# A change to a kernel

A Trainium2 kernel in raw Bass. Each change is traced through the code before it is run; then its result is given, and at the end why.

## The inputs

From the reference program:

~~~python
kernel_name = 'mk_adaln_d1_jaxref_r8_28a4c7'
_drawn_inputs = setup_inputs
def setup_inputs(seed: int=0):
    np.random.seed(seed)
    _w = jnp.asarray
    def _L0_attn_setup():
        import jax, jax.numpy as jnp
        import numpy as np
        EMBED_DIM = 256
        NUM_HEADS = 16
        HEAD_DIM = EMBED_DIM // NUM_HEADS
        KV_C = 64
        Q_C = 192
        B, S = (2, 256)
        SCALE = 1.0 / np.sqrt(HEAD_DIM)
        key = jax.random.key(seed)
        ks = jax.random.split(key, 6)
        init = lambda k, shape: jax.random.normal(k, shape, dtype=jnp.float32) / np.sqrt(shape[1])
        return {'x': jax.random.normal(ks[0], (B, S, EMBED_DIM), dtype=jnp.float32), 'w_dq': init(ks[1], (Q_C, EMBED_DIM)), 'w_uq': init(ks[2], (NUM_HEADS * HEAD_DIM, Q_C)), 'w_dkv': init(ks[3], (KV_C, EMBED_DIM)), 'w_ukv': init(ks[4], (2 * NUM_HEADS * HEAD_DIM, KV_C)), 'w_out': init(ks[5], (EMBED_DIM, EMBED_DIM))}
    _L0_attn_in = _L0_attn_setup()
    def _L0_ffn_setup():
        import jax, jax.numpy as jnp
        import numpy as np
        H = 256
        key = jax.random.key(seed)
        ks = jax.random.split(key, 10)
        s = 1.0 / np.sqrt(H)
        x = jax.random.normal(ks[0], (4, 256, H), dtype=jnp.float32)
        Wg = jax.random.uniform(ks[1], (2, H), jnp.float32, -s, s)
        W0a = jax.random.uniform(ks[2], (2 * H, H), jnp.float32, -s, s)
        b0a = jax.random.uniform(ks[3], (2 * H,), jnp.float32, -s, s)
        W0b = jax.random.uniform(ks[4], (H, 2 * H), jnp.float32, -s, s)
        b0b = jax.random.uniform(ks[5], (H,), jnp.float32, -s, s)
        W1a = jax.random.uniform(ks[6], (2 * H, H), jnp.float32, -s, s)
        b1a = jax.random.uniform(ks[7], (2 * H,), jnp.float32, -s, s)
        W1b = jax.random.uniform(ks[8], (H, 2 * H), jnp.float32, -s, s)
        b1b = jax.random.uniform(ks[9], (H,), jnp.float32, -s, s)
        return {'x': x, 'Wg': Wg, 'W0a': W0a, 'b0a': b0a, 'W0b': W0b, 'b0b': b0b, 'W1a': W1a, 'b1a': b1a, 'W1b': W1b, 'b1b': b1b}
    _L0_ffn_in = _L0_ffn_setup()
    _L0_c = _w((lambda *s: np.random.randn(*s).astype(np.float32) * 0.05)(16, 256))
    _L0_wmod = _w((lambda *s: np.random.randn(*s).astype(np.float32) * 0.05)(256, 6 * 256) * 256 ** (-0.5))
    _d = {'L0_attn_x': _L0_attn_in['x'], 'L0_attn_w_dq': _L0_attn_in['w_dq'], 'L0_attn_w_uq': _L0_attn_in['w_uq'], 'L0_attn_w_dkv': _L0_attn_in['w_dkv'], 'L0_attn_w_ukv': _L0_attn_in['w_ukv'], 'L0_attn_w_out': _L0_attn_in['w_out'], 'L0_ffn_Wg': _L0_ffn_in['Wg'], 'L0_ffn_W0a': _L0_ffn_in['W0a'], 'L0_ffn_b0a': _L0_ffn_in['b0a'], 'L0_ffn_W0b': _L0_ffn_in['W0b'], 'L0_ffn_b0b': _L0_ffn_in['b0b'], 'L0_ffn_W1a': _L0_ffn_in['W1a'], 'L0_ffn_b1a': _L0_ffn_in['b1a'], 'L0_ffn_W1b': _L0_ffn_in['W1b'], 'L0_ffn_b1b': _L0_ffn_in['b1b'], 'L0_c': _L0_c, 'L0_wmod': _L0_wmod}
    _x0 = _d['L0_attn_x']
    _d['L0_attn_x'] = jax.random.normal(jax.random.fold_in(jax.random.key(seed), 1), (16, 256, 256), dtype=_x0.dtype)
    del _x0
    return _d
def setup_inputs(seed=0):
    import zlib
    import numpy as np
    out = dict(_drawn_inputs(seed))
    spreads = {}
    factors = {'L0_ffn_b0a': 8.0, 'L0_ffn_b0b': 8.0, 'L0_ffn_b1a': 8.0, 'L0_ffn_b1b': 8.0}
    for name, (base, spread) in spreads.items():
        noise = np.random.default_rng([zlib.crc32(name.encode()), seed]).standard_normal(out[name].shape)
        drawn = base * np.exp(spread * noise) if base else spread * noise
        out[name] = jnp.asarray(drawn.astype(out[name].dtype))
    for name, factor in factors.items():
        out[name] = (out[name] * factor).astype(out[name].dtype)
    return out
~~~

## The kernel

This version passes the check below. Parts that the changes do not touch are left out, as marked.

~~~python
from contextlib import ExitStack
import concourse.bass as bass
from concourse import mybir
ALU = mybir.AluOpType
ACT = mybir.ActivationFunctionType
AX_X = mybir.AxisListType.X
F32 = mybir.dt.float32
F32R = mybir.dt.float32r
BF16 = mybir.dt.bfloat16
I32 = mybir.dt.int32
P = 128
EPS = 1e-5
# ... lines 13 to 16 left out
def wait(eng, sem, value):
    if value > 0:
        eng.wait_ge(sem, value)
# ... lines 20 to 27 left out
def block_kernel(nc, x, w_dq, w_uqT, w_dkvT, w_ukT, w_uvT, w_outT, wgT, waT, wbT, ba, bb, cT, wmod, out):
    NB, S, D = x.shape
    QC = w_dq.shape[0]
    C = w_dkvT.shape[1]
    HD = 16
    NH = D // HD
    KT = D // P
    TT = S // P
    F = waT.shape[1]
    FT = F // P
    FE = FT // 2
    SCALE = float(HD) ** -0.5
    QROWS = QC // 2
    NSPLIT = len(SPLITS)
    R = NSPLIT * HD
    RM = R + 3
# ... lines 44 to 46 left out
    TOKENS = NB * S
    TS = 4 * P
    TJ = TS // P
    NT = TOKENS // TS + 1
    SLOTS = NT * TS
    ROW = 3 * D + 1
    ctx = ExitStack()
    def sb(name, shape, dt=F32):
        return ctx.enter_context(nc.sbuf_tensor(name, shape, dt))
    def psum(name):
        return ctx.enter_context(nc.psum_tensor(name, [P, 512], F32))
    def sem(name):
        return ctx.enter_context(nc.semaphore(name))
    with ctx:
        ps_s = ctx.enter_context(nc.psum_tensor("ps_s", [P, 1024], F32))
# ... lines 62 to 74 stand in the diff
        bias_b = sb("bias_b", [P, 2 * D])
        gelu_args = sb("gelu_args", [P, 2, FE + 1])
        relu_args = sb("relu_args", [P, 2, FE])
        ident = sb("ident", [P, P])
        ident_b = sb("ident_b", [P, P], BF16)
        past_b, future_b = sb("past_b", [P, P], BF16), sb("future_b", [P, P], BF16)
        below_b, ones_b = sb("below_b", [P, P], BF16), sb("ones_b", [P, P], BF16)
# ... lines 82 to 119 stand in the diff
        in_gap = sb("in_gap", [P, NT * TJ])
        tile_start, tile_bit, tile_second = sb("tile_start", [P, NT]), sb("tile_bit", [P, NT]), sb("tile_second", [P, NT])
        n_first = sb("n_first", [P, 1])
        second_bits, second_mask = sb("second_bits", [P, 1]), sb("second_mask", [P, 1], I32)
        row_of = [sb(f"row_of{i}", [P, TJ], I32) for i in range(2)]
# ... lines 125 to 130 stand in the diff
        cuts = [KT * 6 * D, KT * D, KT * 2 * C, D]
        at = [sum(cuts[:i]) for i in range(5)]
        wmod_raw = raw[:, at[0]:at[1]].rearrange("p (k f) -> p k f", k=KT)
        wout_raw = raw[:, at[1]:at[2]].rearrange("p (k f) -> p k f", k=KT)
        wdkv_raw = raw[:, at[2]:at[3]].rearrange("p (k f) -> p k f", k=KT)
        wuk_raw = raw[:, at[3]:at[4]]
        wa_raw = p1.rearrange("p h s -> p (h s)").rearrange("p (k f) -> p k f", k=KT)
        flat = [c[:].rearrange("p t w -> p (t w)") for c in comb]
        wb_raw = [oT[:], flat[0][:, 0:4 * D].rearrange("p (n d) -> p n d", d=D)]
        wdq_raw, wuq_raw, wuv_raw = z2[:], attn[:], rest_k[:, 0:D]
        wg_raw = rows[1][:, 0:2, :].rearrange("p r d -> p (r d)")
        cT_raw, c_silu = mx[:], mx_rest[:]
# ... lines 143 to 157 stand in the diff
            "ffn_in silu_ready mod_done mod_rows_ready mod_rows_stored modt_ready".split())
        wq_done, w_hi, w_lo, blank, ones_ready, consts_ready, tables_ready, tables_made = (sem(n) for n in
            "wq_done w_hi w_lo blank ones_ready consts_ready tables_ready tables_made".split())
        rows_in0, rows_in1, last_in0, last_in1, q_in0, q_in1, k_in0, k_in1, maxrows_in = (sem(n) for n in
            "rows_in0 rows_in1 last_in0 last_in1 q_in0 q_in1 k_in0 k_in1 maxrows_in".split())
        z1_ready, t1_done, h32_ready, h_hi_ready, h_lo_ready = (sem(n) for n in
# ... lines 164 to 166 left out
        ckv_done, ckv_hi_ready, ckv_ready, v_done, v_ready = (sem(n) for n in
            "ckv_done ckv_hi_ready ckv_ready v_done v_ready".split())
        s_done, max_done, max_split, mt_done = (sem(n) for n in "s_done max_done max_split mt_done".split())
        mt_ready, st_done, exp_done, pv_done, o_ready = (sem(n) for n in "mt_ready st_done exp_done pv_done o_ready".split())
        ot_done, rden_ready, attn_ready, at_done, a_hi_ready, a_lo_ready, op_done, gated_ready, x1_ready = (sem(n) for n in
            "ot_done rden_ready attn_ready at_done a_hi_ready a_lo_ready op_done gated_ready x1_ready".split())
        scaled_ready, g_ready, margin_ready, firsts_ready, count_ready, offset_ready, rank_done, pos_ready = (sem(n) for n in
            "scaled_ready g_ready margin_ready firsts_ready count_ready offset_ready rank_done pos_ready".split())
        number_ready, sorted0, sorted1, so_far_ready, fill_ready, filled = (sem(n) for n in
            "number_ready sorted0 sorted1 so_far_ready fill_ready filled".split())
        st1, mv1, ve1, rs1, st2, mv2, ve2, rs2 = (sem(n) for n in
# ... lines 178 to 191 stand in the diff
                  (wb[0][:, FE:FT, :], wb[1][:, FE:FT, :], wb_raw[1])]
# ... lines 193 to 199 stand in the diff
        TABLES = 7
        def pipeline(step):
# ... lines 202 to 207 left out
        def _(sp):
# ... lines 209 to 233 left out
            def load_last_gate(b):
                if b.off:
                    return
                if b.first:
                    sp.wait_ge(w_lo, ALL_SPLITS)
                wait(sp, put[b.pair], 32 * b.turn)
                for t in range(TT):
                    sp.dma_start(comb[b.pair][:, t, 2 * D:3 * D], rows_dram[b.n:b.n + 1, 3 * D:4 * D].to_broadcast([P, D])
                                 ).then_inc(last_in[b.pair], 16)
# ... lines 243 to 274 left out
            def rest_of_weights(b):
# ... lines 276 to 279 left out
                for k in range(2):
                    half = slice(k * F // 2, (k + 1) * F // 2)
                    if k == 1:
                        sp.wait_ge(consts_ready, CONSTS)
                    sp.dma_start(wb_raw[k], wbT[half, :].rearrange("(k p) f -> p k f", p=P)).then_inc(ffn_in, 16)
                sp.dma_start(wg_raw, wgT.rearrange("(o d) e -> o (d e)", o=1).to_broadcast([P, 2 * D])).then_inc(ffn_in, 16)
                sp.dma_start(bias_a[:], ba).then_inc(ffn_in, 16)
# ... lines 287 to 293 stand in the diff
                stack_k(at(1), 0)
                stack_q(at(1), 2)
                stack_k(at(1), 1)
# ... lines 297 to 315 stand in the diff
                pe.matmul(outp, left[0], right[0], start=start, stop=False, **kw)
                pe.matmul(outp, left[0], right[1], start=False, stop=False, **kw)
                return pe.matmul(outp, left[1], right[0], start=False, stop=stop, **kw)
            READERS = {
                "T1": ((h32_ready, 1, 1),), "Q": ((q1_ready, 1, 1), (qr_ready, 1, 1)), "CKV": ((ckv_ready, 1, 1),),
                "K": ((k1_ready, 1, 1), (kr_ready, 1, 1)), "V": ((v_ready, 1, 1),), "MT": ((mt_ready, 1, 1),),
                "PVa": ((o_ready, 2, 1),), "PVb": ((o_ready, 2, 2),), "OT0": ((attn_ready, 2, 1),), "OT1": ((attn_ready, 2, 2),),
                "AT": ((a_hi_ready, 1, 1), (a_lo_ready, 1, 1)), "OP": ((gated_ready, 1, 1),), "RANK": ((pos_ready, 1, 1),)}
            def bank_left(users):
                for user, b in users:
                    if not b.off:
                        for sem, a_batch, count in READERS[user]:
                            pe.wait_ge(sem, a_batch * b.n + count)
                        return
            def modulation():
                for w in range(2):
                    for f in range(KT):
                        block, col = w * KT + f, w * D + f * P
                        for k in range(KT):
                            mm = pe.matmul(ps_t[:, block * NB:(block + 1) * NB], wmod_raw[:, k, col:col + P],
# ... lines 336 to 340 left out
            def s_chunk(b, c):
# ... lines 342 to 355 left out
                for bank in range(2):
                    mm = masked(ps_s[:, bank * 512:(bank + 1) * 512], a_bank, width - P, future_b)
                mm.then_inc(s_done, 1)
            def st_chunk(b, c):
# ... lines 360 to 373 left out
                for bank in range(2):
                    mm = masked(ps_t[:, bank * 512:(bank + 1) * 512], a_bank, 0, past_b)
                mm.then_inc(st_done, 1)
            def values(b, g, *users):
                if b.off:
# ... lines 379 to 384 stand in the diff
                    h = 4 * g + n
                    dst = BANK[("PVa", "PVb")[g // 2]][32 * n:32 * n + HD + 1, (g % 2) * S:(g % 2 + 1) * S]
                    pe.matmul(dst, v[b.third][:, 0, h, :], p0[:, h, :], start=True, stop=False)
                    mm = pe.matmul(dst[:, P:S], v[b.third][:, 1, h, :], p1[:, h, :], start=False, stop=True)
                mm.then_inc(pv_done, 1)
            def turn_values(b, t, *users):
                if b.off:
                    return
                pe.wait_ge(o_ready, 2 * (b.n + 1))
                bank_left(users)
                for g in range(4):
                    mm = pe.transpose(BANK[f"OT{t}"][:, g * P:(g + 1) * P], oT[:, g, t * P:(t + 1) * P], ident[:])
                mm.then_inc(ot_done, 1)
            def turn(dst, src, done):
                for k in range(KT):
                    for t in range(TT):
                        mm = pe.transpose(dst[:, k * S + t * P:k * S + (t + 1) * P], src[:, t, k * P:(k + 1) * P], ident[:])
                mm.then_inc(done, 1)
            def turn_z1(b, *users):
                if b.off or b.first:
                    return
                pe.wait_ge(z1_ready, b.n + 1)
                bank_left(users)
                turn(BANK["T1"], z1, t1_done)
# ... lines 409 to 414 left out
            def turn_maxima(b, *users):
                if b.off:
                    return
                pe.wait_ge(max_split, 4 * (b.n + 1))
                bank_left(users)
                wait_alone(pe)
                for t in range(TT):
                    mm = pe.transpose(mt_out[:, t * P:(t + 1) * P], mx_parts[:, t, :, :].rearrange("p c h -> p (c h)"), ident_b[:])
                mm.then_inc(mt_done, 1)
# ... lines 424 to 477 left out
            def rank(b, *users):
                if b.off:
                    return
                pe.wait_ge(firsts_ready, b.n + 1)
                pe.wait_ge(count_ready, 2 * (b.n + 1))
                bank_left(users)
                pe.matmul(BANK["RANK"][:, 0:TT], below_b[:], firsts[:, TT * b.n:TT * b.n + TT], start=True, stop=False)
                pe.matmul(BANK["RANK"][:, 0:TT], ones_b[:], count[:, TT * b.n:TT * b.n + TT], start=False, stop=False)
                pe.matmul(BANK["RANK"][:, TT:TT + 1], ones_b[:], count[:, TT * (b.n + 1):TT * (b.n + 1) + 1], start=False, stop=True
                          ).then_inc(rank_done, 1)
# ... lines 488 to 491 left out
            for n in range(KT):
                for k in range(2):
                    mm = pe.matmul(ps_a[:, n * D:(n + 1) * D], wdq_raw[0:QROWS, k, n * P:(n + 1) * P], wuq_raw[0:QROWS, k, :],
# ... lines 495 to 501 left out
            for n, block in enumerate((2, 5, 3, 4)):
                for k in range(KT):
                    mm = pe.matmul(ps_s[0:NB, n * D:(n + 1) * D], c_silu[:, k, :], wmod_raw[:, k, block * D:(block + 1) * D],
                                   start=k == 0, stop=k == KT - 1)
            mm.then_inc(mod_done, 1)
            pe.wait_ge(w_lo, FRONT_SPLITS)
# ... lines 508 to 539 stand in the diff
            UP = (ps_o, ps_a, ps_b, ps_c)
# ... lines 541 to 550 stand in the diff
                pe.wait_ge(up_w_lo, i + 1)
                pe.wait_ge(g_hi_ready, i + 1)
                pe.wait_ge(g_lo_ready, i + 1)
                for n in range(FE):
                    if i:
                        pe.wait_ge(hid_ready, FE * (i - 1) + n + 1)
# ... lines 557 to 559 left out
                    for k in range(KT):
                        mm = product(UP[n][:], (up_w[0][:, k, cols], up_w[1][:, k, cols]), (g_hi[:, k, :], g_lo[:, k, :]),
# ... lines 562 to 569 stand in the diff
                    pe.wait_ge(hid_lo_ready, FE * i + n + 1)
                    for j in range(TJ):
                        tok = slice(j * P, (j + 1) * P)
                        mm = product(ps_s[:, j * D:(j + 1) * D], (hid_hi[:, n, tok], hid_lo[:, n, tok]),
                                     (down_w[0][:, n, :], down_w[1][:, n, :]), n == 0 and j % 2 == 0, n == FE - 1 and j % 2 == 1)
                        if n == FE - 1 and j % 2 == 1:
                            mm.then_inc(down_done, 1)
# ... lines 577 to 584 left out
        def _(act):
# ... lines 586 to 617 left out
            def h_high(b):
                if b.off:
                    return
                act.wait_ge(h32_ready, b.n + 1)
                wait(act, q_done, b.n)
                wait(act, ckv_done, b.n)
                act.activation(h_hi[:], h32[:], ACT.Copy).then_inc(h_hi_ready, 1)
            def attn_hi(b):
                if b.off:
                    return
                act.wait_ge(at_done, b.n + 1)
                wait(act, op_done, b.n)
                act.activation(a_hi[:].rearrange("p k s -> p (k s)"), BANK["AT"][:], ACT.Copy).then_inc(a_hi_ready, 1)
# ... lines 631 to 644 left out
            def k_first(b):
                first_part(b, BANK["K"], parts_k, k_done, kr_ready, k_in, k1_ready)
# ... lines 647 to 657 left out
            def v_copy(b):
                if b.off:
                    return
                act.wait_ge(v_done, b.n + 1)
                if b.n < 3:
                    act.wait_ge(blank, b.n + 2)
                wait(act, pv_done, 4 * (b.n - 2))
                act.activation(v[b.third][:, :, :, 0:HD], BANK["V"][:].rearrange("p (t h e) -> p t h e", t=TT, h=NH), ACT.Copy).then_inc(v_ready, 1)
            def maxima_rows(b):
                if b.off:
# ... lines 668 to 674 stand in the diff
                act.wait_ge(st_done, CH * b.n + c + 1)
                wait(act, pv_done, 4 * (b.n - 1) + (2, 1, 2, 4, 3, 4)[c])
                if b.first and c == 0:
                    act.wait_ge(w_lo, ALL_SPLITS)
# ... lines 679 to 705 stand in the diff
                return (mask >> i) & 1
            def up_weights(i):
                if i >= NT:
# ... lines 709 to 717 stand in the diff
                act.wait_ge(tg_done, i + 1)
                wait(act, up_done, FE * i)
                act.activation(g_hi[:].rearrange("p k s -> p (k s)"), ps_t[:], ACT.Copy).then_inc(g_hi_ready, 1)
            def gelu(i, n):
                act.wait_ge(up_done, FE * i + n + 1)
                wait(act, hid_lo_ready, FE * (i - 1) + n + 1)
                act.activation(hid[:, n, :], UP[n][:], ACT.Gelu, bias=gelu_args[:, bass.ds(expert(i), 1), n],
                               scale=gelu_args[:, bass.ds(expert(i), 1), FE]).then_inc(gelu_done, 1)
            def hidden_high(i, n):
                act.wait_ge(hid_ready, FE * i + n + 1)
                act.activation(hid_hi[:, n, :], hid[:, n, :], ACT.Copy).then_inc(hid_hi_ready, 1)
# ... lines 729 to 738 stand in the diff
                hidden_high(i, 2)
# ... lines 740 to 743 left out
        def _(dve):
# ... lines 745 to 763 left out
            def second_stats(b):
                if b.off:
                    return
                stats(b, 1, comb[b.pair][:, :, D:2 * D], x1_ready, b.n + 1)
# ... lines 768 to 819 left out
                    dve.tensor_copy(n_so_far[:], BANK["RANK"][:, TT:TT + 1]).then_inc(so_far_ready, 1)
                    dve.wait_ge(so_far_ready, 1)
                    dve.tensor_scalar(fill_slot[:], slot[:, 0:FILLS], n_so_far[:], None, ALU.add).then_inc(fill_ready, 1)
                dve.tensor_tensor(pos[b.pair][:], BANK["RANK"][:, 0:TT], offset[:], ALU.add).then_inc(pos_ready, 1)
# ... lines 824 to 883 left out
            def split_maxima(b):
# ... lines 885 to 890 left out
                dve.scalar_tensor_tensor(out=mx_rest[:], in0=mx[:], scalar=-1.0, in1=mx_parts[:, :, 0, :],
                                         op0=ALU.mult, op1=ALU.subtract).then_inc(max_split, 1)
                dve.wait_ge(max_split, 4 * b.n + 2)
                dve.tensor_copy(mx_parts[:, :, 1, :], mx_rest[:]).then_inc(max_split, 1)
                dve.wait_ge(max_split, 4 * b.n + 3)
                dve.tensor_tensor(mx_parts[:, :, 2, :], mx_rest[:], mx_parts[:, :, 1, :], ALU.subtract).then_inc(max_split, 1)
            def divide(b, t):
                if b.off:
                    return
                src = BANK[f"OT{t}"][:].rearrange("p (h e) -> p h e", h=NH)
                dve.wait_ge(ot_done, 2 * b.n + t + 1)
                dve.reciprocal(rden[:, t, :], src[:, :, HD]).then_inc(rden_ready, 1)
                dve.wait_ge(rden_ready, 2 * b.n + t + 1)
                wait(dve, at_done, b.n)
                dve.tensor_tensor(attn[:, t, :].rearrange("p (h e) -> p h e", h=NH), src[:, :, 0:HD],
                                  rden[:, t, :].unsqueeze(2).to_broadcast([P, NH, HD]), ALU.mult).then_inc(attn_ready, 1)
            def part_rest(b, src, parts, rest, done, part_ready, rest_ready, third_ready):
# ... lines 908 to 922 left out
                dve.tensor_tensor(a_lo[:].rearrange("p k s -> p (k s)"), BANK["AT"][:], a_hi[:].rearrange("p k s -> p (k s)").bitcast(F32),
                                  ALU.subtract).then_inc(a_lo_ready, 1)
# ... lines 925 to 932 left out
                    ins = dve.tensor_tensor(gated[:, t, :], BANK["OP"][:, t * D:(t + 1) * D], rows[b.pair][:, 0, :], ALU.mult)
                ins.then_inc(gated_ready, 1)
            def ckv_low(b):
# ... lines 936 to 938 left out
                dve.tensor_tensor(ckv[C:2 * C, :], BANK["CKV"][C:2 * C, 0:S], ckv[C:2 * C, :].bitcast(F32), ALU.subtract).then_inc(ckv_ready, 1)
            def later_stats(b):
                if not b.first:
                    first_stats(b)
            def later_normalise(b):
                if not b.first:
                    normalise(b)
            def step(at):
                row_max(at(2), 0)
                ckv_low(at(1))
                divide(at(4), 0)
# ... lines 950 to 969 stand in the diff
            UP = (ps_o, ps_a, ps_b, ps_c)
            dve.wait_ge(total_done, 1)
            dve.tensor_copy(n_first[:], ps_o[:, 0:1]).then_inc(total_ready, 1)
# ... lines 973 to 981 left out
            dve.scalar_tensor_tensor(out=in_gap[:], in0=slot[:], scalar=n_first[:], in1=gap[:], op0=ALU.is_ge, op1=ALU.mult).then_inc(gap_ready, 1)
            dve.wait_ge(mask_ready, 1)
            mask = dve.value_load(second_mask[0:1, 0:1], min_val=0, max_val=(1 << NT) - 1)
            def expert(i):
                return (mask >> i) & 1
            def up_weights(i):
                if i >= NT:
# ... lines 989 to 997 stand in the diff
                dve.wait_ge(g_hi_ready, i + 1)
                dve.tensor_tensor(g_lo[:].rearrange("p k s -> p (k s)"), ps_t[:], g_hi[:].rearrange("p k s -> p (k s)").bitcast(F32), ALU.subtract
                                  ).then_inc(g_lo_ready, 1)
            def target_rows(i):
                if i >= NT:
# ... lines 1003 to 1011 stand in the diff
                                         op0=ALU.add, op1=ALU.max).then_inc(hid_ready, 1)
# ... lines 1013 to 1043 stand in the diff
                return pool.affine_select(out=dst, in_=dst, compare_op=ALU.is_ge, fill=fill, base=base,
                                          pattern=[[steps, P]], channel_multiplier=by_row)
            pool.memset(ident[:], 0.0).then_inc(consts_ready, 1)
# ... lines 1047 to 1061 left out
            def inverse_deviation(b, n):
                if b.off:
                    return
                ve, rs = ln_ve[n], ln_rs[n]
                s_ve, s_rs, used = ((ve1, rs1, z1_ready), (ve2, rs2, g_ready))[n]
                pool.wait_ge(s_ve, b.n + 1)
                wait(pool, used, b.n)
                pool.tensor_tensor(rs[:], ve[:], neg_half[:], ALU.pow).then_inc(s_rs, 1)
            def add_attn(b):
                if b.off:
                    return
                pool.wait_ge(gated_ready, b.n + 1)
                wait(pool, put[b.pair], 32 * b.turn)
                if b.n < 2:
                    pool.wait_ge(mod_rows_stored, 16)
                    pool.wait_ge(w_lo, ALL_SPLITS)
                wait_alone(pool)
                pool.tensor_tensor(comb[b.pair][:, :, D:2 * D], gated[:], xs[:, slots_of(b), :], ALU.add).then_inc(x1_ready, 1)
            def number_rows(b):
                if b.off:
                    return
                wait(pool, put[b.pair], 32 * b.turn)
                if b.n < 2:
                    pool.wait_ge(mod_rows_stored, 16)
                    pool.wait_ge(w_lo, ALL_SPLITS)
                pool.iota(comb[b.pair][:, :, ROW - 1].bitcast(I32), [[P, TT]], base=S * b.n, channel_multiplier=1).then_inc(number_ready, 1)
# ... lines 1088 to 1107 left out
            def h_low(b):
                if b.off:
                    return
                pool.wait_ge(h_hi_ready, b.n + 1)
                pool.tensor_tensor(h_lo[:], h32[:], h_hi[:].bitcast(F32), ALU.subtract).then_inc(h_lo_ready, 1)
# ... lines 1113 to 1138 left out
            pool.tensor_copy(tile_start[:], ints[:, 0:NT]).then_inc(tables_made, 1)
            for i in range(NT):
                ins = pool.memset(tile_bit[:, i:i + 1], float(1 << i))
            ins.then_inc(tables_made, 1)
            def later_inverse(b):
# ... lines 1144 to 1164 stand in the diff
                pool.wait_ge(out_ready, 2 * i + q + 1)
# ... lines 1166 to 1178 stand in the diff
    import concourse.bacc as bacc
    from concourse.bass_utils import run_bass_kernel_spmd
# ... lines 1181 to 1200 left out
~~~

## The check

Each version is built for the chip and then run in the instruction-level simulator with its race detector on. The run must end, and the outputs must be finite and agree with the reference within bounds. A version can fail by a data race, a semaphore race, a deadlock, NaN or inf, wrong values, a read of memory that it has not written, or a refusal by the build. The simulator fills memory that was never written with NaN and refuses most reads of bytes that still belong to an earlier tile.

## Change 1, to the kernel above

~~~diff
--- before.py
+++ after.py
@@ -62,13 +62,6 @@
         ps_t = ctx.enter_context(nc.psum_tensor("ps_t", [P, 1024], F32))
         ps_o = psum("ps_o")
         ps_a, ps_b, ps_c = psum("ps_a"), psum("ps_b"), psum("ps_c")
-        XR = 8
-        xs = sb("xs", [P, XR * TT, D])
-        wq = [sb(f"wq{i}", [P, KT, D], F32R) for i in range(2)]
-        wdkv = [sb(f"wdkv{i}", [P, KT, 2 * C], F32R) for i in range(2)]
-        wuk = [sb(f"wuk{i}", [P, D], F32R) for i in range(2)]
-        wuv = [sb(f"wuv{i}", [P, D], F32R) for i in range(2)]
-        wout = [sb(f"wout{i}", [P, KT, D], F32R) for i in range(2)]
         wa = [sb(f"wa{i}", [P, KT, F], F32R) for i in range(2)]
         wb = [sb(f"wb{i}", [P, FT, D], F32R) for i in range(2)]
         bias_a = sb("bias_a", [P, FT])
@@ -82,38 +75,12 @@
         neg_half = sb("neg_half", [P, TT])
         modT = sb("modT", [P, NB, 4])
         choice_w = sb("choice_w", [P, D])
-        z1 = sb("z1", [P, TT, D])
-        h32 = sb("h32", [P, KT, S])
-        h_hi, h_lo = sb("h_hi", [P, KT, S], F32R), sb("h_lo", [P, KT, S], F32R)
-        parts_q, parts_k = sb("parts_q", [P, 3, KT * S], BF16), sb("parts_k", [P, 3, KT * S], BF16)
-        rest_q, rest_k = sb("rest_q", [P, KT * S]), sb("rest_k", [P, KT * S])
-        ckv = sb("ckv", [P, S], F32R)
-        v = [sb(f"v{i}", [P, TT, NH, HD + 1]) for i in range(3)]
-        mx = sb("mx", [P, TT, NH])
-        mx_parts = sb("mx_parts", [P, TT, 3, NH], BF16)
-        mx_rest = sb("mx_rest", [P, TT, NH])
-        mx_rows = sb("mx_rows", [3 * NH, S], BF16)
-        p_all = sb("p_all", [P, 2 * TJ * ROW])
-        p0 = p_all[:, 0:NH * S].rearrange("p (h s) -> p h s", h=NH)
-        p1 = p_all[:, NH * S:NH * S + NH * P].rearrange("p (h s) -> p h s", h=NH)
-        oT = sb("oT", [P, 4, S])
-        rden = sb("rden", [P, TT, NH])
-        attn = sb("attn", [P, TT, D])
-        a_hi, a_lo = sb("a_hi", [P, KT, S], F32R), sb("a_lo", [P, KT, S], F32R)
-        z2 = sb("z2", [P, TT, D])
-        gated = z2
-        rows = [sb(f"rows{i}", [P, 3, D]) for i in range(2)]
-        comb = [sb(f"comb{i}", [P, TT, ROW]) for i in range(2)]
         margin = sb("margin", [P, TT])
         firsts = sb("firsts", [P, NB * TT], BF16)
         count = sb("count", [P, NB * TT + 1], BF16)
         from_end = sb("from_end", [P, NB * TT])
         offset = sb("offset", [P, TT])
         pos = [sb(f"pos{i}", [P, TT], I32) for i in range(2)]
-        ln_st = [sb(f"ln_st{i}", [P, TT, 6]) for i in range(2)]
-        ln_mv = [sb(f"ln_mv{i}", [P, TT, 2]) for i in range(2)]
-        ln_ve = [sb(f"ln_ve{i}", [P, TT]) for i in range(2)]
-        ln_rs = [sb(f"ln_rs{i}", [P, TT]) for i in range(2)]
         ints = sb("ints", [P, NT * TJ], I32)
         slot = sb("slot", [P, NT * TJ])
         gap = sb("gap", [P, NT * TJ])
@@ -125,6 +92,43 @@
         n_so_far = sb("n_so_far", [P, 1])
         FILLS = (TS + S) // P
         fill_slot = sb("fill_slot", [P, FILLS], I32)
+        attention = ctx.enter_context(ExitStack())
+        def early(name, shape, dt=F32):
+            return attention.enter_context(nc.sbuf_tensor(name, shape, dt))
+        XR = 8
+        qs, ks = ([early(f"{side}{i}", [RM, NH, S], BF16) for i in range(3)] for side in ("qs", "ks"))
+        xs = early("xs", [P, XR * TT, D])
+        wq = [early(f"wq{i}", [P, KT, D], F32R) for i in range(2)]
+        wdkv = [early(f"wdkv{i}", [P, KT, 2 * C], F32R) for i in range(2)]
+        wuk = [early(f"wuk{i}", [P, D], F32R) for i in range(2)]
+        wuv = [early(f"wuv{i}", [P, D], F32R) for i in range(2)]
+        wout = [early(f"wout{i}", [P, KT, D], F32R) for i in range(2)]
+        z1 = early("z1", [P, TT, D])
+        h32 = early("h32", [P, KT, S])
+        h_hi, h_lo = early("h_hi", [P, KT, S], F32R), early("h_lo", [P, KT, S], F32R)
+        parts_q, parts_k = early("parts_q", [P, 3, KT * S], BF16), early("parts_k", [P, 3, KT * S], BF16)
+        rest_q, rest_k = early("rest_q", [P, KT * S]), early("rest_k", [P, KT * S])
+        ckv = early("ckv", [P, S], F32R)
+        v = [early(f"v{i}", [P, TT, NH, HD + 1]) for i in range(3)]
+        mx = early("mx", [P, TT, NH])
+        mx_parts = early("mx_parts", [P, TT, 3, NH], BF16)
+        mx_rest = early("mx_rest", [P, TT, NH])
+        mx_rows = early("mx_rows", [3 * NH, S], BF16)
+        p_all = early("p_all", [P, NH * (S + P)])
+        p0 = p_all[:, 0:NH * S].rearrange("p (h s) -> p h s", h=NH)
+        p1 = p_all[:, NH * S:].rearrange("p (h s) -> p h s", h=NH)
+        oT = early("oT", [P, 4, S])
+        rden = early("rden", [P, TT, NH])
+        attn = early("attn", [P, TT, D])
+        a_hi, a_lo = early("a_hi", [P, KT, S], F32R), early("a_lo", [P, KT, S], F32R)
+        z2 = early("z2", [P, TT, D])
+        gated = z2
+        rows = [early(f"rows{i}", [P, 3, D]) for i in range(2)]
+        comb = [early(f"comb{i}", [P, TT, ROW]) for i in range(2)]
+        ln_st = [early(f"ln_st{i}", [P, TT, 6]) for i in range(2)]
+        ln_mv = [early(f"ln_mv{i}", [P, TT, 2]) for i in range(2)]
+        ln_ve = [early(f"ln_ve{i}", [P, TT]) for i in range(2)]
+        ln_rs = [early(f"ln_rs{i}", [P, TT]) for i in range(2)]
         rows_dram = nc.dram_tensor("mod_rows_scratch", (NB, 4 * D), F32, kind="Internal").ap()
         sorted_dram = nc.dram_tensor("sorted_scratch", (SLOTS, ROW), F32, kind="Internal").ap()
         raw = p_all[:]
@@ -143,15 +147,14 @@
         past, future, below = (flat[0][:, 4 * D + i * P:4 * D + (i + 1) * P] for i in range(3))
         mod_rows = flat[1][0:NB, 0:4 * D].rearrange("p (r d) -> p r d", d=D)
         sign = flat[1][0:NB, 4 * D:6 * D].rearrange("p (r d) -> p r d", d=D)
-        with ExitStack() as attention:
-            qs, ks = ([attention.enter_context(nc.sbuf_tensor(f"{side}{i}", [RM, NH, S], BF16)) for i in range(3)]
-                      for side in ("qs", "ks"))
+        attention.close()
+        TILES = 6
         up_w = [sb(f"up_w{i}", [P, KT, FE * P], F32R) for i in range(2)]
         down_w = [sb(f"down_w{i}", [P, FE, D], F32R) for i in range(2)]
         hid_hi, hid_lo = sb("hid_hi", [P, FE, TS], F32R), sb("hid_lo", [P, FE, TS], F32R)
         hid = sb("hid", [P, FE, TS])
         g_hi, g_lo = sb("g_hi", [P, KT, TS], F32R), sb("g_lo", [P, KT, TS], F32R)
-        tile_rows = [p_all[:, i * TJ * ROW:(i + 1) * TJ * ROW].rearrange("p (j w) -> p j w", w=ROW) for i in range(2)]
+        tile_rows = [sb(f"tile_rows{i}", [P, TJ, ROW]) for i in range(TILES)]
         x_in0, x_in1, weights_in, mod_in, mod_rest_in = (sem(n) for n in
             "x_in0 x_in1 weights_in mod_in mod_rest_in".split())
         ffn_in, silu_ready, mod_done, mod_rows_ready, mod_rows_stored, modt_ready = (sem(n) for n in
@@ -178,14 +181,14 @@
             "st1 mv1 ve1 rs1 st2 mv2 ve2 rs2".split())
         total_done, total_ready, bits_ready, mask_ready, gap_ready = (sem(n) for n in
             "total_done total_ready bits_ready mask_ready gap_ready".split())
-        tile_in0, tile_in1, tg_done, g_hi_ready, g_lo_ready, up_w_hi, up_w_lo, down_w_hi, down_w_lo = (sem(n) for n in
-            "tile_in0 tile_in1 tg_done g_hi_ready g_lo_ready up_w_hi up_w_lo down_w_hi down_w_lo".split())
+        tg_done, g_hi_ready, g_lo_ready, up_w_hi, up_w_lo, down_w_ready = (sem(n) for n in
+            "tg_done g_hi_ready g_lo_ready up_w_hi up_w_lo down_w_ready".split())
         up_done, gelu_done, hid_ready, hid_hi_ready, hid_lo_ready, down_part, down_done = (sem(n) for n in
             "up_done gelu_done hid_ready hid_hi_ready hid_lo_ready down_part down_done".split())
-        y_ready, y_gated, out_ready, row_of_ready, out_stored = (sem(n) for n in
-            "y_ready y_gated out_ready row_of_ready out_stored".split())
+        y_ready, y_gated, out_ready, row_of_ready = (sem(n) for n in "y_ready y_gated out_ready row_of_ready".split())
+        g_in, rest_in, out_stored = ([sem(f"{n}{i}") for i in range(TILES)] for n in ("g_in", "rest_in", "out_stored"))
         x_in, rows_in, last_in, put = (x_in0, x_in1), (rows_in0, rows_in1), (last_in0, last_in1), (sorted0, sorted1)
-        q_in, k_in, tile_in = (q_in0, q_in1), (k_in0, k_in1), (tile_in0, tile_in1)
+        q_in, k_in = (q_in0, q_in1), (k_in0, k_in1)
         splits = [(wdkv[0][:], wdkv[1][:], wdkv_raw), (wuk[0][:], wuk[1][:], wuk_raw), (wuv[0][:], wuv[1][:], wuv_raw),
                   (wq[0][:], wq[1][:], ps_a[:].rearrange("p (k f) -> p k f", k=KT)), (wout[0][:], wout[1][:], wout_raw),
                   (wa[0][:], wa[1][:], wa_raw), (wb[0][:, 0:FE, :], wb[1][:, 0:FE, :], wb_raw[0]),
@@ -193,7 +196,7 @@
         FRONT_SPLITS, BACK_SPLITS, ALL_SPLITS = 4, 5, len(splits)
         ST = ((1, 0, 8), (0, 0, 4), (0, 4, 4), (1, 8, 8), (0, 8, 4), (0, 12, 4))
         ST_OF_GROUP = (2, 3, 5, 6)
-        BANK = dict(T1=ps_c, Q=ps_b, CKV=ps_o, K=ps_c, V=ps_b, MT=ps_a, OT0=ps_a, OT1=ps_c, AT=ps_a, OP=ps_a, RANK=ps_c,
+        BANK = dict(T1=ps_c, Q=ps_b, CKV=ps_o, K=ps_c, V=ps_b, MT=ps_o, OT0=ps_a, OT1=ps_c, AT=ps_a, OP=ps_a, RANK=ps_c,
                     PVa=ps_o, PVb=ps_b)
         LAGS = 5
         CONSTS = 13
@@ -287,7 +290,6 @@
                 sp.dma_start(bias_b[:], bb.to_broadcast([P, 2 * D])).then_inc(ffn_in, 16)
             def step(at):
                 load_maxima(at(3))
-                load_last_gate(at(4))
                 rest_of_weights(at(0))
                 stack_q(at(1), 0)
                 stack_q(at(1), 1)
@@ -297,19 +299,28 @@
                 stack_k(at(1), 2)
                 store_mod_rows(at(1))
                 load_rows(at(3))
+                load_last_gate(at(4))
                 prefetch_x(at(-2))
             pipeline(step)
-            def load_tile(i):
+            def tile_source(i):
+                return sorted_dram[i * TS:(i + 1) * TS, :].rearrange("(j p) w -> p j w", p=P)
+            def load_g(i):
                 if i >= NT:
                     return
-                wait(sp, out_stored, 16 * TJ * (i - 1))
-                sp.dma_start(tile_rows[i % 2], sorted_dram[i * TS:(i + 1) * TS, :].rearrange("(j p) w -> p j w", p=P)
-                             ).then_inc(tile_in[i % 2], 16)
+                k = i % TILES
+                wait(sp, out_stored[k], 16 * TJ * (i // TILES))
+                sp.dma_start(tile_rows[k][:, :, 0:D], tile_source(i)[:, :, 0:D]).then_inc(g_in[k], 16)
+            def load_rest(i):
+                k = i % TILES
+                sp.dma_start(tile_rows[k][:, :, D:ROW], tile_source(i)[:, :, D:ROW]).then_inc(rest_in[k], 16)
             for n in range(2):
                 sp.wait_ge(put[n], 16 * NB)
+            load_g(0)
             for i in range(NT):
-                load_tile(i)
-            sp.wait_ge(out_stored, 16 * TJ * NT)
+                load_g(i + 1)
+                load_rest(i)
+            for i in range(NT - TILES, NT):
+                sp.wait_ge(out_stored[i % TILES], 16 * TJ * (i // TILES + 1))
         @block.tensor
         def _(pe):
             def product(outp, left, right, start, stop, **kw):
@@ -379,6 +390,7 @@
                     return
                 if g == 0:
                     pe.wait_ge(v_ready, b.n + 1)
+                    pe.wait_ge(mt_ready, b.n + 1)
                 pe.wait_ge(exp_done, CH * b.n + ST_OF_GROUP[g])
                 bank_left(users)
                 for n in range(4):
@@ -508,32 +520,32 @@
             def step(at):
                 s_chunk(at(2), 0)
                 compress(at(1), ("PVa", at(4)), ("CKV", at(2)))
-                turn_values(at(4), 0, ("MT", at(3)), ("OP", at(5)))
-                turn_values(at(4), 1, ("T1", at(1)), ("RANK", at(6)))
+                turn_values(at(4), 0, ("OP", at(5)))
+                turn_values(at(4), 1, ("RANK", at(6)), ("T1", at(1)), ("K", at(2)))
+                turn_maxima(at(3), ("PVa", at(4)), ("MT", at(4)))
                 project_q(at(1), ("PVb", at(4)), ("V", at(2)))
-                st_chunk(at(3), 0)
                 s_chunk(at(2), 1)
                 expand_k(at(1), ("OT1", at(4)), ("T1", at(1)))
-                st_chunk(at(3), 1)
+                st_chunk(at(3), 0)
                 turn_attn(at(4), ("OT0", at(4)))
                 s_chunk(at(2), 2)
-                st_chunk(at(3), 2)
+                st_chunk(at(3), 1)
                 expand_v(at(1), ("Q", at(1)))
                 s_chunk(at(2), 3)
+                st_chunk(at(3), 2)
+                turn_z1(at(0), ("K", at(1)))
+                project_out(at(4), ("AT", at(4)))
+                s_chunk(at(2), 4)
                 st_chunk(at(3), 3)
                 values(at(3), 0, ("CKV", at(1)), ("PVa", at(4)))
-                project_out(at(4), ("AT", at(4)))
-                s_chunk(at(2), 4)
+                rank(at(5), ("T1", at(0)), ("K", at(1)), ("OT1", at(4)), ("RANK", at(6)))
+                s_chunk(at(2), 5)
                 st_chunk(at(3), 4)
                 values(at(3), 1)
-                rank(at(5), ("K", at(1)), ("OT1", at(4)), ("RANK", at(6)))
-                s_chunk(at(2), 5)
                 st_chunk(at(3), 5)
-                turn_z1(at(0), ("RANK", at(5)), ("K", at(1)))
                 values(at(3), 2, ("V", at(1)), ("PVb", at(4)))
                 values(at(3), 3)
-                turn_maxima(at(2), ("OP", at(4)), ("MT", at(3)))
-            mt_out = BANK["MT"][0:3 * NH, 0:P].bitcast(BF16)
+            mt_out = BANK["MT"][0:3 * NH, S:S + P].bitcast(BF16)
             pipeline(step)
             pe.wait_ge(pos_ready, NB)
             pe.matmul(ps_o[:, 0:1], ones_b[:], count[:, NB * TT:NB * TT + 1], start=True, stop=True).then_inc(total_done, 1)
@@ -541,10 +553,10 @@
             def turn_tile(i):
                 if i >= NT:
                     return
-                pe.wait_ge(tile_in[i % 2], 16 * (i // 2 + 1))
+                pe.wait_ge(g_in[i % TILES], 16 * (i // TILES + 1))
                 for k in range(KT):
                     for j in range(TJ):
-                        mm = pe.transpose(ps_t[:, k * TS + j * P:k * TS + (j + 1) * P], tile_rows[i % 2][:, j, k * P:(k + 1) * P], ident[:])
+                        mm = pe.transpose(ps_t[:, k * TS + j * P:k * TS + (j + 1) * P], tile_rows[i % TILES][:, j, k * P:(k + 1) * P], ident[:])
                 mm.then_inc(tg_done, 1)
             def up(i):
                 pe.wait_ge(up_w_hi, i + 1)
@@ -562,8 +574,7 @@
                                      k == 0, k == KT - 1)
                     mm.then_inc(up_done, 1)
             def down(i):
-                pe.wait_ge(down_w_hi, i + 1)
-                pe.wait_ge(down_w_lo, i + 1)
+                pe.wait_ge(down_w_ready, 2 * (i + 1))
                 wait(pe, y_ready, 2 * i)
                 for n in range(FE):
                     pe.wait_ge(hid_hi_ready, FE * i + n + 1)
@@ -668,7 +679,7 @@
                     return
                 act.wait_ge(mt_done, b.n + 1)
                 wait(act, maxrows_in, 16 * b.n)
-                act.activation(mx_rows[:], BANK["MT"][0:3 * NH, 0:P].bitcast(BF16), ACT.Copy).then_inc(mt_ready, 1)
+                act.activation(mx_rows[:], BANK["MT"][0:3 * NH, S:S + P].bitcast(BF16), ACT.Copy).then_inc(mt_ready, 1)
             def exponentials(b, c):
                 if b.off:
                     return
@@ -679,27 +690,28 @@
                 tile, h0, n = ST[c]
                 act.activation((p0, p1)[tile][:, h0:h0 + n, :], ps_t[:].rearrange("p (h s) -> p h s", h=n), ACT.Exp, scale=SCALE).then_inc(exp_done, 1)
             def step(at):
-                maxima_rows(at(3))
                 values_copy(at(4), 1)
                 ckv_hi(at(1))
+                maxima_rows(at(3))
                 q_first(at(1))
+                k_first(at(1))
                 exponentials(at(3), 0)
                 q_second(at(1))
-                k_first(at(1))
+                attn_hi(at(4))
                 exponentials(at(3), 1)
-                attn_hi(at(4))
                 k_second(at(1))
+                v_copy(at(1))
                 exponentials(at(3), 2)
-                v_copy(at(1))
+                modulate(at(0))
+                h_high(at(0))
                 exponentials(at(3), 3)
                 exponentials(at(3), 4)
                 values_copy(at(3), 0)
                 exponentials(at(3), 5)
-                modulate(at(0))
-                h_high(at(0))
                 rest_of_weights(at(1))
             pipeline(step)
             UP = (ps_o, ps_a, ps_b, ps_c)
+            act.activation(hid[:, 0, 0:1], gelu_args[:, 0, 0:1], ACT.Gelu)
             act.wait_ge(mask_ready, 1)
             mask = act.value_load(second_mask[0:1, 0:1], min_val=0, max_val=(1 << NT) - 1)
             def expert(i):
@@ -709,9 +721,9 @@
                     return
                 wait(act, up_done, FE * i)
                 act.activation(up_w[0][:], wa[0][:, :, bass.ds(expert(i) * (FE * P), FE * P)], ACT.Copy).then_inc(up_w_hi, 1)
-            def down_weights(i):
+            def down_weights(i, part):
                 wait(act, down_done, 2 * i)
-                act.activation(down_w[0][:], wb[0][:, bass.ds(expert(i) * FE, FE), :], ACT.Copy).then_inc(down_w_hi, 1)
+                act.activation(down_w[part][:], wb[part][:, bass.ds(expert(i) * FE, FE), :], ACT.Copy).then_inc(down_w_ready, 1)
             def tile_high(i):
                 if i >= NT:
                     return
@@ -729,10 +741,11 @@
             up_weights(0)
             tile_high(0)
             for i in range(NT):
-                down_weights(i)
+                down_weights(i, 0)
                 gelu(i, 0)
                 gelu(i, 1)
                 hidden_high(i, 0)
+                down_weights(i, 1)
                 gelu(i, 2)
                 hidden_high(i, 1)
                 gelu(i, 3)
@@ -950,20 +963,20 @@
                 divide(at(4), 1)
                 q_rest(at(1))
                 row_max(at(2), 1)
+                later_stats(at(0))
                 k_rest(at(1))
+                later_normalise(at(0))
                 row_max(at(2), 2)
                 attn_low(at(4))
+                second_stats(at(5))
                 row_max(at(2), 3)
-                later_stats(at(0))
+                modulate_2(at(5))
+                choose_expert(at(5))
                 row_max(at(2), 4)
                 gate_attn(at(4))
                 place(at(5))
-                later_normalise(at(0))
                 row_max(at(2), 5)
                 split_maxima(at(2))
-                second_stats(at(4))
-                modulate_2(at(4))
-                choose_expert(at(4))
                 rest_of_modulation(at(0))
                 rest_of_weights(at(1))
             pipeline(step)
@@ -989,9 +1002,6 @@
                     return
                 wait(dve, up_done, FE * i)
                 dve.tensor_copy(up_w[1][:], wa[1][:, :, bass.ds(expert(i) * (FE * P), FE * P)]).then_inc(up_w_lo, 1)
-            def down_weights(i):
-                wait(dve, down_done, 2 * i)
-                dve.tensor_copy(down_w[1][:], wb[1][:, bass.ds(expert(i) * FE, FE), :]).then_inc(down_w_lo, 1)
             def tile_low(i):
                 if i >= NT:
                     return
@@ -1003,9 +1013,11 @@
                     return
                 if i == 0:
                     dve.wait_ge(gap_ready, 2)
-                dve.wait_ge(tile_in[i % 2], 16 * (i // 2 + 1))
+                dve.wait_ge(rest_in[i % TILES], 16 * (i // TILES + 1))
+                if i >= 2:
+                    dve.wait_ge(out_stored[(i - 2) % TILES], 16 * TJ * ((i - 2) // TILES + 1))
                 dve.scalar_tensor_tensor(out=row_of[i % 2][:], in0=in_gap[:, TJ * i:TJ * i + TJ], scalar=float(NO_ROW),
-                                         in1=tile_rows[i % 2][:, :, ROW - 1].bitcast(I32), op0=ALU.mult, op1=ALU.max).then_inc(row_of_ready, 1)
+                                         in1=tile_rows[i % TILES][:, :, ROW - 1].bitcast(I32), op0=ALU.mult, op1=ALU.max).then_inc(row_of_ready, 1)
             def hidden(i, n):
                 dve.wait_ge(gelu_done, FE * i + n + 1)
                 dve.scalar_tensor_tensor(out=hid[:, n, :], in0=UP[n][:], scalar=relu_args[:, bass.ds(expert(i), 1), n], in1=hid[:, n, :],
@@ -1013,31 +1025,42 @@
             def hidden_low(i, n):
                 dve.wait_ge(hid_hi_ready, FE * i + n + 1)
                 dve.tensor_tensor(hid_lo[:, n, :], hid[:, n, :], hid_hi[:, n, :].bitcast(F32), ALU.subtract).then_inc(hid_lo_ready, 1)
-            def add_bias(i):
+            def half_rows(i, q):
+                return tile_rows[i % TILES][:, 2 * q:2 * q + 2, :]
+            def add_bias(i, q):
                 if i < 0:
                     return
-                for q in range(2):
-                    dve.wait_ge(down_done, 2 * i + q + 1)
-                    dve.tensor_tensor(tile_rows[i % 2][:, 2 * q:2 * q + 2, 0:D], ps_s[:, 512 * q:512 * (q + 1)].rearrange("p (j d) -> p j d", d=D),
-                                      bias_b[:, bass.ds(expert(i) * D, D)].unsqueeze(1).to_broadcast([P, 2, D]), ALU.add).then_inc(y_ready, 1)
+                dve.wait_ge(down_done, 2 * i + q + 1)
+                dve.tensor_tensor(half_rows(i, q)[:, :, 0:D], ps_s[:, 512 * q:512 * (q + 1)].rearrange("p (j d) -> p j d", d=D),
+                                  bias_b[:, bass.ds(expert(i) * D, D)].unsqueeze(1).to_broadcast([P, 2, D]), ALU.add).then_inc(y_ready, 1)
+            def gate(i, q):
+                if i < 0:
+                    return
+                some = half_rows(i, q)
+                dve.wait_ge(y_ready, 2 * i + q + 1)
+                dve.wait_ge(rest_in[i % TILES], 16 * (i // TILES + 1))
+                dve.tensor_tensor(some[:, :, 0:D], some[:, :, 0:D], some[:, :, 2 * D:3 * D], ALU.mult).then_inc(y_gated, 1)
             up_weights(0)
             tile_low(0)
-            target_rows(0)
             for i in range(NT):
-                add_bias(i - 1)
-                down_weights(i)
+                add_bias(i - 1, 0)
+                add_bias(i - 1, 1)
                 hidden(i, 0)
+                gate(i - 1, 0)
                 hidden(i, 1)
                 hidden_low(i, 0)
+                gate(i - 1, 1)
                 hidden(i, 2)
                 hidden_low(i, 1)
                 hidden(i, 3)
                 hidden_low(i, 2)
                 hidden_low(i, 3)
                 up_weights(i + 1)
+                target_rows(i)
                 tile_low(i + 1)
-                target_rows(i + 1)
-            add_bias(NT - 1)
+            for q in range(2):
+                add_bias(NT - 1, q)
+                gate(NT - 1, q)
         @block.gpsimd
         def _(pool):
             def triangle(dst, fill, steps, by_row, base):
@@ -1144,21 +1167,19 @@
                 if not b.first:
                     inverse_deviation(b, 0)
             def step(at):
+                later_inverse(at(0))
                 q_third(at(1))
                 k_third(at(1))
-                later_inverse(at(0))
+                inverse_deviation(at(5), 1)
+                h_low(at(0))
+                number_rows(at(4))
+                add_attn(at(4))
                 put_rows(at(5))
                 fill_gap(at(5))
-                number_rows(at(4))
-                add_attn(at(4))
-                inverse_deviation(at(4), 1)
-                h_low(at(0))
             pipeline(step)
             out_rows = out.rearrange("b s d -> (b s) d")
             def finish_half(i, q):
-                some = tile_rows[i % 2][:, 2 * q:2 * q + 2, :]
-                pool.wait_ge(y_ready, 2 * i + q + 1)
-                pool.tensor_tensor(some[:, :, 0:D], some[:, :, 0:D], some[:, :, 2 * D:3 * D], ALU.mult).then_inc(y_gated, 1)
+                some = tile_rows[i % TILES][:, 2 * q:2 * q + 2, :]
                 pool.wait_ge(y_gated, 2 * i + q + 1)
                 pool.tensor_tensor(some[:, :, 0:D], some[:, :, 0:D], some[:, :, D:2 * D], ALU.add).then_inc(out_ready, 1)
             def put_half(i, q):
@@ -1166,13 +1187,12 @@
                 pool.wait_ge(row_of_ready, i + 1)
                 for j in range(2 * q, 2 * q + 2):
                     pool.indirect_dma_start(out_rows, bass.IndirectOffsetOnAxis(ap=row_of[i % 2][:, j:j + 1], axis=0),
-                                            tile_rows[i % 2][:, j, 0:D], None, bounds_check=TOKENS - 1, oob_is_err=False
-                                            ).then_inc(out_stored, 16)
+                                            tile_rows[i % TILES][:, j, 0:D], None, bounds_check=TOKENS - 1, oob_is_err=False
+                                            ).then_inc(out_stored[i % TILES], 16)
             for i in range(NT):
-                finish_half(i, 0)
-                put_half(i, 0)
-                finish_half(i, 1)
-                put_half(i, 1)
+                for q in range(2):
+                    finish_half(i, q)
+                    put_half(i, q)
 def kernel(L0_attn_x, L0_attn_w_dq, L0_attn_w_uq, L0_attn_w_dkv, L0_attn_w_ukv, L0_attn_w_out, L0_ffn_Wg,
            L0_ffn_W0a, L0_ffn_b0a, L0_ffn_W0b, L0_ffn_b0b, L0_ffn_W1a, L0_ffn_b1a, L0_ffn_W1b, L0_ffn_b1b, L0_c, L0_wmod):
     import numpy as np
~~~

### Trace

1. The hunks in order.
- The attention buffers move from `sb` to `early`. `p_all` becomes 6144 columns, and `attention.close()` now frees all of them.
- The late buffers `up_w` to `g_lo`, then six `tile_rows`, are laid over the freed space.
- Semaphores: `tile_in0/1`, `down_w_hi/lo` and the single `out_stored` go. `down_w_ready` and per-slot `g_in`, `rest_in`, `out_stored` come.
- `MT` moves from `ps_a` to `ps_o`, fp32 columns S:S+P (256:384).
- SP moves `load_last_gate` later and splits tile loads into g and rest.
- PE reorders `step`, moves `turn_maxima` to at(3), and adds a `mt_ready` wait in `values`.
- ACT reorders `step`, adds a dummy Gelu and takes both halves of `down_weights`.
- DVE moves `second_stats`, `modulate_2`, `choose_expert` to at(5), takes over `gate`, and moves `target_rows`.
- Pool moves `inverse_deviation(…,1)` to at(5) and drops the multiply.

2. Space. qs/ks: 6 x 16*256*2 = 49152 bytes. `up_w` 8192, `down_w` 8192, `hid_hi/lo` 16384, `hid` 8192, `g` 8192: also 49152, so exactly qs/ks. The six `tile_rows` are 6 x 4*769*4 = 73824 bytes, starting at `xs`. From `xs` to `ckv` is 50176 bytes, v adds 6528, the maxima buffers 960, giving 57664; so `tile_rows` ends inside `p_all` (24576 bytes) and does not reach `comb`. The late set is smaller than the early set, so the peak does not grow from it. `raw` needs 3072+512+256+256 = 4096 columns of 6144.

3. Does `load_g(0)` overwrite live attention data? SP waits `put[n], 16 * NB` = 256 on each, which is 8 batches x 32. A completed put of batch 15 follows its x1, gated output, values, exponentials and both score passes, so the last reads of `xs`, weights, `v`, `parts`, `rest` and `p_all` precede it. `wait(sp, put…)` closes it.

4. Dummy Gelu: writes `hid[:, 0, 0:1]`, at byte 32768, which is `ks1`. Its last batch is 13. ACT has already waited `st_done` for batch 15, and PE runs in order, so batch 13 reads are over. `gelu_args` is written in left-out lines during weight setup; its first writer cannot be named, but the in-order engines' later batch results that ACT awaits follow step 1's work. It looks ordered.

5. Tile semaphores, NT = 9, TILES = 6. `load_g(6)` waits `out_stored[0]` at 64 = four DMAs of 16, the full count. Tile 8 is slot 2: `g_in[2]` at 32. The final loop covers i = 3..8 with values 64,64,64,128,128,128. In iteration 5 SP waits on tile 0's stores before `load_rest(5)`; tile 0 needs nothing from tile 5, so no cycle. `row_of[i % 2]` is rewritten only after the full `out_stored[(i - 2) % TILES]`. Each semaphore holds one tile at a time.

6. `gate` multiplies in place after `y_ready` and `rest_in`; Pool waits `y_gated`, which carries `rest_in` to its read of D:2D. `down_w_ready` rises twice per tile from ACT alone, and PE waits 2*(i+1); the rewrite waits `down_done, 2 * i`. Counts agree.

7. `gated = z2`. DVE now runs `modulate_2(at(5))` before `gate_attn(at(4))`. `second_stats(at(5))` waits `x1_ready`, so Pool has read batch at(5)'s gated values; z2 is then used on DVE, and gated is written after that, likely behind waits of `gate_attn` that are left out. `load_rows(at(3))` shares `rows` with at(5); its waits are left out, so nothing is concluded there.

8. Pool's order: `later_inverse(at(0))`, q_third, k_third, then `inverse_deviation(at(5), 1)`, waiting on DVE after `attn_low(at(4))`. DVE's later `place(at(5))` needs PE `rank`, which needs `choose_expert(at(5))` earlier on DVE. No printed cycle appears.

9. `ps_c`: `turn_z1(at(0), ("K", at(1)))`, then `rank` waits `T1` at(0), then OT1 next step waits `RANK` at(6). Each user is covered by the first listed batch that is on.

10. `ps_o`. A middle step: at(1) = 8, at(3) = 6, at(4) = 5. PE issues `compress(at(1), …)`, filling `BANK["CKV"]` = ps_o columns 0:256. Two `turn_values` follow, then `turn_maxima(at(3), ("PVa", at(4)), ("MT", at(4)))`, writing ps_o partitions 0:48, columns 256:384. `bank_left` takes the first user that is on and returns: it waits `o_ready` >= 2*5+1 = 11 only.

11. Who reads CKV meanwhile? ACT runs `values_copy(at(4), 1)`, `ckv_hi(at(1))`, `maxima_rows(at(3))`. `ckv_hi`'s body is left out, but `ckv_low` subtracts `ckv[C:2 * C, :]` from `BANK["CKV"][C:2 * C, 0:S]` on DVE, so a high part was written from that bank before, and rows 0:C need a source too. Does anything make PE wait for these reads before `turn_maxima`? `turn_values` waits `o_ready` 12, which ACT raises before `ckv_hi`; OP at(5) and RANK at(6) belong to earlier batches; `max_split` 28 was raised a step earlier. `ckv_ready` is not waited until `expand_k` needs it or `values` waits `("CKV", at(1))`, both later. So PE's write and ACT's read of ps_o are unordered.

12. Is that harmless because the columns differ? No byte overlaps: 0:256 against 256:384. The Trainium skill's PSUM page says a different address in the same bank and 32-partition quadrant still collides, and asks for semaphores by bank x quadrant. MT occupies quadrants 0 and 1. DVE's `ckv_low` reads partitions 64:128, quadrants 2 and 3, so it escapes at quadrant grain. A `ckv_hi` over all 128 partitions, which the layout strongly suggests, shares quadrants 0 and 1 with the transposes. Eight transposes lie between them on PE, so a timed overlap is not sure, but no wait forbids it.

13. The reverse direction: `values` group 0 now waits `mt_ready`, so PVa does not overwrite MT early; the next `compress` waits PVa of at(4). That side is covered.

14. Weighing: the tile phase, the memory overlay and the counts hold. The one unordered pair found is MT's transposes against the `ckv_hi` read in ps_o, from the first step where at(3) and at(1) are both on (batches 0 and 2). The bytes are disjoint, so a check by bytes alone would let it through; a check by bank would report it. The forecast is a PSUM bank conflict, with real doubt from the left-out body of `ckv_hi`.

Verdict before the run: it fails with a data race (chance of passing: 46 in 100).

### Result

The version failed with a data race.

~~~text
PsumBankConflict: PSUM bank conflict (core 0): Activation READ(ps_o) and the earlier PE WRITE(ps_o) both use PSUM bank 4, partitions 0-31, and nothing orders them: the earlier instruction is PE instruction #146 and engine Activation is only synchronized with PE instructions through #144.
Prior Instruction I-910 :  PE Matmult out=[dt.bfloat16@ps_o_set+640:[[1024, 48], [1, 128]]] in=[dt.bfloat16@ident_b_set:[[128, 128], [1, 128]], dt.bfloat16@mx_parts_set+48:[[96, 128], [1, 48]]] start_tensor_calc=True stop_tensor_calc=True is_transpose=True tile_size=(128, 64) tile_position=(0, 0)  update:S[mt_done]++1
Current Instruction I-5412 : ACT Activation wait:S[v_done]>=2 out=[dt.float32r@ckv_set:[[256, 128], [1, 256]]] in=[dt.float32@ps_o_set:[[512, 128], [1, 256]], 0, 1, 0] func=ActivationFunctionType.Copy  update:S[ckv_hi_ready]++1
~~~

## Trying a fix

Steps 10 to 12 found this: I-910 is `turn_maxima` for batch 0, PE #146, and I-5412 is `ckv_hi`, likely for batch 2, synchronized only through #144. Bank 4 is `ps_o`. A repair must make the transposes wait for `ckv_ready` of `at(1)`, which follows both CKV readers.

~~~diff
--- before.py
+++ after.py
@@ -523,5 +523,5 @@
                 turn_values(at(4), 0, ("OP", at(5)))
                 turn_values(at(4), 1, ("RANK", at(6)), ("T1", at(1)), ("K", at(2)))
-                turn_maxima(at(3), ("PVa", at(4)), ("MT", at(4)))
+                turn_maxima(at(3), ("CKV", at(1)), ("PVa", at(4)), ("MT", at(4)))
                 project_q(at(1), ("PVb", at(4)), ("V", at(2)))
                 s_chunk(at(2), 1)
~~~

`ckv_low` raises `ckv_ready` after `ckv_hi_ready`, so both reads precede the transposes. On ACT, `ckv_hi` stands before `maxima_rows`; on DVE, only `row_max(at(2), 0)` stands before `ckv_low`, and its scores are already issued. No new cycle appears. `compress` already waited for the older PVa, and when `at(1)` is off the old waits remain. Left-out waits or a second fault in the reordered steps or tile phase remain the risk. Chance of passing: 77 in 100.

The patched version passed the check.

The run confirms that the wait orders the pair; it proves no left-out wait, and the patched version was not run on a chip. The patch cures the fault but adds more order than needed: `ckv_ready` also waits for `ckv_low`, in quadrants 2 and 3, so that overlap is given up. "A repair must" is false: `ckv_hi_ready` or another bank could serve. That `ckv_ready` follows `ckv_hi_ready` rests on left-out lines.

## Why change 1 failed

The rule is bank by quadrant: by the Trainium skill's PSUM page, two engines that access one bank and 32-partition quadrant at the same time collide whatever the columns, so each such pair must be ordered. Before the change `MT=ps_a` kept these transposes out of the bank of `CKV`, and `("OP", at(4)), ("MT", at(3))` ordered them in their own. On a chip an overlap in time would raise `PSUM_COLLISION` and can corrupt ACT's read, by that page.

The trace in hindsight. Steps 10 to 12 decided it. The message settles the left-out read that step 12 inferred: 128 partitions by 256 columns. Step 14's pairing of batches 0 and 2 agrees with the message, if `v_done` is waited at the batch number, which is likely. Step 12's "Eight transposes lie between them on PE" holds for the middle step traced, but is false for that first step: at(4) is off, both `turn_values` calls return, and none lies between. Step 12's exemption of `ckv_low` holds. The byte sums of step 2, the semaphore values of step 5 and the 11 of step 10 recount correctly. Steps 4 and 7 rest on left-out lines; the passing run found no fault there but does not show which waits hold them.

To carry over. When a change moves a result into another PSUM bank, list every read and write of that bank, and check that each one by another engine is ordered, by a wait or a chain of waits, against the new write and against the reads of its result wherever they share a 32-partition quadrant. This holds even where the columns are disjoint, and on first trips where the listed users are off.
